# A change to a kernel

A Trainium2 kernel in raw Bass. Each change is traced through the code before it is run; then its result is given, and at the end why.

## The inputs

The reference program's inputs, by name, type and shape:

~~~text
x: float32 [16, 512, 128]
adj: int32 [16, 512, 512]
L0_gnn_W: float32 [128, 128]
L0_gnn_a_1: float32 [128, 1]
L0_gnn_a_2: float32 [128, 1]
L0_gnn_a_12: float32 [128, 128]
L0_gnn_W_1: float32 [128, 128]
L0_gnn_W_2: float32 [128, 128]
L0_ffn_gate_w: float32 [128, 16]
L0_ffn_gate_b: float32 [16]
L0_ffn_w1: float32 [16, 128, 256]
L0_ffn_b1: float32 [16, 256]
L0_ffn_w2: float32 [16, 256, 128]
L0_ffn_b2: float32 [16, 128]
L0_ffn_gamma: float32 [128]
L0_ffn_beta: float32 [128]
~~~

## The kernel

This version passes the check below. Parts that the changes do not touch are left out, as marked.

~~~python
from contextlib import ExitStack
import concourse.bass as bass
from concourse import mybir
F32 = mybir.dt.float32
BF16 = mybir.dt.bfloat16
I32 = mybir.dt.int32
U32 = mybir.dt.uint32
ALU = mybir.AluOpType
ACT = mybir.ActivationFunctionType
AX_X = mybir.AxisListType.X
P = 128
ALPHA = 0.2
NEG_INF = -9e15
EPS = 1e-5
FAR = float(1 << 20)
def graph_attention_and_routed_experts(nc, x, adj, W, a_1, a_2, a_12, W_1, W_2, gate_w, gate_b, w1, b1, w2, b2,
                                       gamma, beta, out):
    G, N, D = x.shape
    TPG = N // P
    TILES = G * TPG
    TOK = G * N
    E, _, F = w1.shape
    FC = F // P
    K = 2
    assert D == P and N == 512 and FC == 2 and E == 16
    META = 2
# ... lines 27 to 36 stand in the diff
        def sb(name, shape, dt=F32):
            return ctx.enter_context(nc.sbuf_tensor(name, shape, dt))
        def sem(name):
            return ctx.enter_context(nc.semaphore(name))
        bank = [ctx.enter_context(nc.psum_tensor(f"bank{i}", [P, 512], F32)) for i in range(8)]
        ident = sb("ident", [P, P])
        ident_bf = sb("ident_bf", [P, P], BF16)
        ones_bf = sb("ones_bf", [P, P], BF16)
        before_bf = sb("before_bf", [P, P], BF16)
# ... lines 46 to 48 left out
        half = sb("half", [P, 2 * TPG])
# ... lines 50 to 59 left out
        u2 = sb("u2", [P, 1])
        W21 = sb("W21", [P, 2 * D])
        gate_sb = sb("gate_sb", [P, E])
        gate_bias = sb("gate_bias", [P, E])
        w1_sb = sb("w1_sb", [P, E * F])
        w2_sb = sb("w2_sb", [P, E * FC * D])
        b1_rows = sb("b1_rows", [E * FC, P])
        b1_cols = sb("b1_cols", [P, E * FC])
# ... lines 68 to 70 left out
        x_sb = sb("x_sb", [P, TILES, D])
        xn_all = sb("xn_all", [P, TILES, D])
        token2 = sb("token2", [P, TILES])
        ay4 = sb("ay4", [P, TILES])
# ... lines 75 to 88 stand in the diff
        rinv = sb("rinv", [P, TPG])
        bn = sb("bn", [P, 2 * TPG, 6])
        mv = sb("mv", [P, 2 * TPG, 2])
        var_eps = sb("var_eps", [P, 2 * TPG])
        rstd = sb("rstd", [P, 2 * TPG])
        row = sb("row", [P, TPG, ROW])
        row_out = sb("row_out", [P, TPG, ROW])
        slots = sb("slots", [P, TPG, K], U32)
        x2T = sb("x2T", [P, N])
# ... lines 98 to 102 left out
        member = sb("member", [P, TPG, E], BF16)
        base = sb("base", [P, E])
        place = sb("place", [P, TPG, E])
# ... lines 106 to 109 left out
        ntile_i = sb("ntile_i", [P, E], I32)
        PADC = 8
        scan = [sb(f"scan{i}", [P, PADC + E]) for i in range(2)]
        passed = sb("passed", [P, XT, E])
        expert_of = sb("expert_of", [P, XT])
        start_of = sb("start_of", [P, XT])
# ... lines 116 to 146 stand in the diff
        s_pv, s_z, s_zneg, s_e = sem("pv_done"), sem("z_made"), sem("zneg_made"), sem("elu_exp_made")
        s_zs = sem("z_steps")
        s_x2t, s_x2t_sb = sem("x2T_done"), sem("x2T_copied")
        s_gate = sem("gate_steps")
        s_member, s_rank, s_slot = sem("member_made"), sem("rank_done"), sem("slots_made")
        s_bin = sem("rows_in_bins")
        s_tab, s_tab_done, s_pad = sem("table_steps"), sem("table_made"), sem("padding_written")
# ... lines 154 to 160 stand in the diff
        s_yy = [sem(f"results_loaded_{u}") for u in range(2)]
        s_fin, s_fmv, s_frs, s_fn, s_fo = sem("final_steps"), sem("final_var"), sem("final_rstd"), sem("final_scaled"), sem("final_made")
        s_out = [sem(f"out_stored_{u}") for u in range(2)]
        s_settled = {name: sem(f"waited_{name}") for name in ("Pool", "DVE")}
        def wait_for(eng, s, value):
            if not isinstance(value, int) or value > 0:
                eng.wait_ge(s, value)
        def settle(eng):
            eng.sem_inc(s_settled[eng.engine.name], 1)
# ... lines 170 to 174 left out
        class Steps:
            def __init__(self, eng, s, turn, each):
                self.eng, self.s, self.turn, self.each, self.n = eng, s, turn, each, 0
            def did(self, ins):
                ins.then_inc(self.s, 1)
                self.n += 1
            def wait(self):
                self.eng.wait_ge(self.s, self.turn * self.each + self.n)
# ... lines 183 to 193 stand in the diff
        named = [0]
        def int_registers(eng, table, at, n, high):
            named[0] += 1
            regs = [eng.alloc_register(f"{table.name}_{named[0]}_{i}") for i in range(n)]
            eng.reg_load(regs, table[0:1, bass.ds(at, n)] if not isinstance(at, int) else table[0:1, at:at + n])
            out = [nc.s_assert_within(eng.snap(r), 0, high, skip_runtime_bounds_check_because="made from counts")
                   for r in regs]
            return out, regs
        def free_registers(eng, regs):
# ... lines 203 to 211 stand in the diff
            x_v = x.rearrange("g (i p) d -> g p i d", p=P)
            adj_v = adj.rearrange("g (i p) j -> g p i j", p=P)
            sp.dma_start(x_sb[:, 0:TPG, :], x_v[0]).then_inc(s_x, 16)
            sp.dma_start(adj_sb[:, :, :], adj_v[0]).then_inc(s_adj, 16)
            sp.wait_ge(s_x, 16)
            sp.dma_start(x_sb[:, TPG:2 * TPG, :], x_v[1]).then_inc(s_x, 16)
            def load_adj(g):
                sp.wait_ge(s_mask, g)
                src = adj_v[g] if isinstance(g, int) else adj_v[bass.ds(g, 1)].rearrange("a p i j -> p (a i) j")
                sp.dma_start(adj_sb[:, :, :], src).then_inc(s_adj, 16)
            with sp.Fori(1, G - 1) as g:
                load_adj(g)
                sp.wait_ge(s_x, 16 * g + 16)
                sp.dma_start(x_sb[:, bass.ds((g + 1) * TPG, TPG), :],
                             x_v[bass.ds(g + 1, 1)].rearrange("a p i d -> p (a i) d")).then_inc(s_x, 16)
# ... lines 227 to 231 left out
            for e0 in range(0, E, 8):
                at, regs = int_registers(sp, base_i, e0, 8, PAD_ROW)
                for e in range(8):
                    sp.dma_start(bins[bass.ds(at[e], P), :], pad_rows[:, :]).then_inc(s_pad, 16)
                free_registers(sp, regs)
            sp.wait_ge(s_pad, 16 * E)
            sp.wait_ge(s_tab_done, 1)
            sp.wait_ge(s_bin, 16 * K * TILES)
            def loads(k):
                at, regs = int_registers(sp, first_row_i, k * TU, TU, PAD_ROW)
                for u in range(TU):
                    t = k * TU + u
                    wait_for(sp, s_tx, t - TU + 1)
                    wait_for(sp, s_y, t - TU + 1)
                    sp.dma_start(xg[:, u, :], bins[bass.ds(at[u], P), :]).then_inc(s_xg[u], 16)
# ... lines 247 to 250 left out
            for u in range(TU):
                sp.wait_ge(s_sc[u], 16 * TURNS)
            res_v = results.rearrange("(g i p k) d -> g p i (k d)", g=G, p=P, k=K)
            out_v = out.rearrange("g (i p) d -> g p i d", p=P)
            def load_results(h, b):
# ... lines 256 to 258 left out
                sp.dma_start(yy[:, b, :, :], src).then_inc(s_yy[b], 16)
            def store(h, b):
# ... lines 261 to 263 left out
                sp.dma_start(dst, outn[:, b, :, :]).then_inc(s_out[b], 16)
# ... lines 265 to 272 left out
            for b in range(2):
                sp.wait_ge(s_out[b], 16 * (G // 2))
        @block.gpsimd
        def _(pool):
# ... lines 277 to 291 left out
            nc.gpsimd.iota(bin_start[:, :], [[BIN, E]], base=0, channel_multiplier=0,
                           allow_small_or_imprecise_dtypes=True)
            nc.gpsimd.iota(base[:, :], [[BIN, E]], base=0, channel_multiplier=0,
                           allow_small_or_imprecise_dtypes=True)
            nc.gpsimd.iota(tile_no[:, :], [[1, XT]], base=0, channel_multiplier=0,
# ... lines 297 to 312 stand in the diff
                settle(pool)
                for i in range(TPG):
                    for j in range(K):
# ... lines 316 to 326 stand in the diff
                    pool.wait_ge(s_y, k * TU + u + 1)
                    settle(pool)
                    nc.gpsimd.indirect_dma_start(results, bass.IndirectOffsetOnAxis(ap=dest[:, u:u + 1], axis=0),
                                                 y[:, u, :], None, bounds_check=TOK * K - 1,
                                                 oob_is_err=False).then_inc(s_sc[u], 16)
            with pool.Fori(0, TURNS) as k:
                scatter_results(k)
            def final_rstd(g):
# ... lines 335 to 342 stand in the diff
        @block.scalar
        def _(act):
            def bcast(v, n):
# ... lines 346 to 351 left out
            act.dma_start(w1_sb[:, :].rearrange("p (e f) -> p e f", e=E), w1.rearrange("e p f -> p e f")).then_inc(s_late, 16)
# ... lines 353 to 358 left out
            def pt_copy(k, i):
# ... lines 360 to 362 left out
                nc.scalar.copy(probT[:, 0, :], bank[2][:, :]).then_inc(s_pta, 1)
            def relu(k, i):
                act.wait_ge(s_s, k * TPG + i + 1)
                if i == 0:
                    act.wait_ge(s_ay, k + 1)
# ... lines 368 to 373 left out
            def body(k):
                if has(k, 0):
                    act.wait_ge(s_ft, k + 1)
                    wait_for(act, s_hv, 2 * k)
                    nc.scalar.copy(featT[:, :], bank[4][:, :]).then_inc(s_ft_sb, 1)
                    act.wait_ge(s_qt, k + 1)
                    wait_for(act, s_s, k * TPG)
                    nc.scalar.activation(qT[:, :], bank[5][:, :], ACT.Identity, bias=u1[:, :]).then_inc(s_qt_sb, 1)
                if has(k, 1):
                    pt_copy(k, 0)
                if has(k, 0):
# ... lines 385 to 390 stand in the diff
                    exps(k, 1)
                    relu(k, 2)
                    relu(k, 3)
# ... lines 394 to 400 stand in the diff
                    exps(k, 3)
                    for pair in range(2):
                        act.wait_ge(s_hv, 2 * k + pair + 1)
                        if pair == 0:
                            wait_for(act, s_z, k)
                        nc.scalar.copy(vh[:, 2 * pair:2 * pair + 2, :].rearrange("p a b -> p (a b)"),
                                       bank[4 + pair][:, :]).then_inc(s_hv_sb, 1)
                if has(k, 1):
                    act.wait_ge(s_zneg, k)
                    nc.scalar.activation(zneg[:, :, :], zneg[:, :, :], ACT.Exp).then_inc(s_e, 1)
            act.wait_ge(s_wt_sb, 4)
            turns(act, body)
            act.wait_ge(s_gate, G * GATE_STEPS)
            nc.scalar.activation(wexp[:, :], gap[:, :], ACT.Exp).then_inc(s_gap, 1)
            def x_copy(t, u):
                act.wait_ge(s_tx, t + 1)
# ... lines 417 to 429 stand in the diff
            with act.Fori(1, TURNS - 1) as k:
                ffn(k)
            ffn(TURNS - 1, last=True)
        @block.tensor
        def _(pe):
            mm = nc.tensor.matmul
# ... lines 436 to 439 left out
            nc.tensor.transpose(bank[0][:, 2 * P:2 * P + E * FC], b1_rows[:, :], ident[0:E * FC, 0:E * FC]).then_inc(s_wt, 1)
# ... lines 441 to 443 left out
            mm(bank[1][:, D + 1:D + 2], WT[:, :], a2_sb[:, :], start=True, stop=True).then_inc(s_wt, 1)
            pe.wait_ge(s_wt_sb, 6)
            mm(bank[2][:, 0:D], WT[:, :], C_sb[:, :], start=True, stop=True).then_inc(s_wt, 1)
            pe.wait_ge(s_wt_sb, 7)
            def prob_transposes(k, i):
# ... lines 449 to 451 left out
                for c in range(TPG):
                    last = nc.tensor.transpose(bank[2 + i % 2][:, c * P:(c + 1) * P], prob[:, i, c * P:(c + 1) * P],
                                               ident[:, :])
                last.then_inc(s_pt, 1)
            def scores(k, i):
# ... lines 457 to 461 left out
                mm(bank[i % 2][:, :], qT[:, i * P:(i + 1) * P], featT[:, :], start=False, stop=True).then_inc(s_s, 1)
            def values(k, i):
# ... lines 464 to 467 left out
                for c in range(TPG):
                    last = mm(bank[6][:, i * P:(i + 1) * P], probT[:, i % 2, c * P:(c + 1) * P], vh[:, c, 0:D],
                              start=(c == 0), stop=(c == TPG - 1))
                last.then_inc(s_pv, 1)
            def body(k):
                if has(k, 0):
                    pe.wait_ge(s_feat, k + 1)
                    wait_for(pe, s_hv_sb, 2 * k - 1)
# ... lines 476 to 521 stand in the diff
                                  W21[:, :], start=True, stop=True)
                        if i % 2:
                            last.then_inc(s_hv, 1)
            turns(pe, body)
            pe.wait_ge(s_late, 16 * 5)
            pe.wait_ge(s_tab_done, 1)
            def x_transpose(t, k, u):
# ... lines 529 to 564 stand in the diff
            ffn(0, first=True)
            with pe.Fori(1, TURNS - 1) as k:
                ffn(k)
            ffn(TURNS - 1, last=True)
        @block.vector
        def _(dve):
# ... lines 571 to 582 left out
            def xt(k, i):
                t = k * TPG + i
                return x_sb[:, t, :] if isinstance(t, int) else x_sb[:, bass.ds(t, 1), :].rearrange("p a d -> p (a d)")
            def xg_of(k):
                return x_sb[:, k * TPG:(k + 1) * TPG, :] if isinstance(k, int) else x_sb[:, bass.ds(k * TPG, TPG), :]
            def mask(k):
                dve.wait_ge(s_adj, 16 * (k + 1))
                wait_for(dve, s_s, k * TPG)
                V.tensor_scalar(no_edge[:, :, :], adj_sb[:, :, :], 0.0, NEG_INF, ALU.is_le, ALU.mult).then_inc(s_mask, 1)
            def stats(k, o, s_stats, s_made):
                settle(dve)
                for i in range(TPG):
                    last = V.bn_stats(bn[:, o + i, :], xt(k, i))
                last.then_inc(s_stats, 1)
                dve.wait_ge(s_stats, k + 1)
                settle(dve)
                for i in range(TPG):
                    last = V.bn_aggr(mv[:, o + i, :], bn[:, o + i, :])
                last.then_inc(s_made, 1)
            V.memset(mv[:, :, :], 1.0).then_inc(s_bn, 1)
            dve.wait_ge(s_bn, 1)
# ... lines 604 to 623 stand in the diff
                        wait_for(dve, s_pt, (k - 1) * TPG + i + 1)
                        settle(dve)
                        V.tensor_tensor_reduce(prob[:, i, :], bank[i % 2][:, :], relu4[:, i % 2, :], -ALPHA, 3e38,
                                               ALU.add, ALU.min, row_min[:, i:i + 1]).then_inc(s_em, 1)
                    if has(k, 1) and i % 2 == 0:
                        n = (k - 1) * TPG + i + 1
# ... lines 630 to 637 stand in the diff
                    zs.did(V.reciprocal(rinv[:, :], tiles_of(row_sum, k - 1)))
                    zs.wait()
                    dve.wait_ge(s_pv, k * TPG)
                    for i in range(TPG):
                        last = V.scalar_tensor_tensor(out=z[:, i, :], in0=bank[6][:, i * P:(i + 1) * P],
                                                      scalar=rinv[:, i:i + 1], in1=vh[:, i, D:2 * D], op0=ALU.mult,
                                                      op1=ALU.add)
# ... lines 645 to 658 stand in the diff
                    zs.did(V.scalar_tensor_tensor(out=xg_of(k - 1), in0=zneg[:, :, :], scalar=-1.0, in1=z[:, :, :],
                                                  op0=ALU.add, op1=ALU.add))
# ... lines 661 to 675 stand in the diff
                        last = V.tensor_scalar(row[:, i, 0:D], xt(k - 1, i), mv[:, TPG + i, 0:1],
                                               rstd[:, TPG + i:TPG + i + 1], ALU.subtract, ALU.mult)
# ... lines 678 to 683 stand in the diff
                settle(dve)
                for i in range(TPG):
                    last = V.max(top[:, i, :], logit[:, i, :])
                s.did(last)
                s.wait()
                settle(dve)
                for i in range(TPG):
                    V.max_index(top_no[:, i, :], top[:, i, :], logit[:, i, :])
                s.did(V.tensor_tensor(tiles_of(gap, g), top[:, :, 1:2].rearrange("p a b -> p (a b)"),
                                      top[:, :, 0:1].rearrange("p a b -> p (a b)"), ALU.subtract))
                s.wait()
                s.did(V.tensor_copy(chosen[:, :, :], top_no[:, :, 0:K]))
                s.wait()
                V.tensor_copy(row[:, :, D:D + 1].rearrange("p a b -> p (a b)"), tiles_of(token2, g))
                V.tensor_copy(row[:, :, D + 1:D + 2], chosen[:, :, 0:1])
                s.did(V.tensor_tensor(onehot[:, :, :],
                                      expert_no[:, :].rearrange("p (a e) -> p a e", a=1).to_broadcast((P, TPG * K, E)),
                                      chosen[:, :, :].rearrange("p a b -> p (a b)").rearrange("p (a b) -> p a b", b=1).to_broadcast((P, TPG * K, E)),
                                      ALU.is_equal))
                s.wait()
                oh = onehot[:, :, :].rearrange("p (a k) e -> p a k e", k=K)
                V.tensor_tensor(member[:, :, :], oh[:, :, 0, :], oh[:, :, 1, :], ALU.add).then_inc(s_member, 1)
                s.end()
# ... lines 707 to 722 stand in the diff
                s.end()
            dve.wait_ge(s_const, 1)
            turns(dve, body)
            tb = Steps(dve, s_tab, 0, 999)
            dve.wait_ge(s_slots, G * SLOT_STEPS)
            tb.did(V.tensor_copy(base_i[:, :], base[:, :]))
            tb.did(V.tensor_tensor(cnt[:, :], base[:, :], bin_start[:, :], ALU.subtract))
            tb.wait()
# ... lines 731 to 733 left out
            tb.wait()
            tb.did(V.tensor_scalar(ntile_i[:, :], cnt_i[:, :], 7, None, ALU.logical_shift_right))
            tb.wait()
            tb.did(V.tensor_copy(scan[0][:, PADC:], ntile_i[:, :]))
            for n, by in enumerate((1, 2, 4, 8)):
                tb.wait()
                a, b = scan[n % 2], scan[1 - n % 2]
                tb.did(V.tensor_tensor(b[:, PADC:], a[:, PADC:], a[:, PADC - by:PADC + E - by], ALU.add))
            tb.wait()
# ... lines 743 to 745 left out
            tb.wait()
            tb.did(V.tensor_reduce(expert_of[:, :], passed[:, :, :], AX_X, ALU.add))
            tb.wait()
            tb.did(V.tensor_tensor(passed[:, :, :], passed[:, :, :], ends, ALU.mult))
            tb.wait()
# ... lines 751 to 759 stand in the diff
                                          op0=ALU.mult, op1=ALU.add))
            tb.wait()
            V.tensor_scalar(first_row_i[:, :], first_row[:, :], float(PAD_ROW), None, ALU.min).then_inc(s_tab_done, 1)
            dve.wait_ge(s_late, 16 * 5)
            dve.wait_ge(s_tab_done, 1)
            def out_of(t, u, e, tn):
                dve.wait_ge(s_mm2, t + 1)
                wait_for(dve, s_sc[u], 16 * tn)
                V.scalar_tensor_tensor(out=dest[:, u:u + 1], in0=xg[:, u, D + 1:D + 2],
# ... lines 769 to 790 stand in the diff
            with dve.Fori(2, TURNS - 1) as k:
                ffn(k)
            ffn(TURNS - 1, last=True)
            dve.wait_ge(s_gap, 1)
            V.tensor_scalar(wsum[:, :], wexp[:, :], 1.0, None, ALU.add).then_inc(s_w, 1)
# ... lines 796 to 798 left out
            V.tensor_tensor(wt[:, 1, :], wexp[:, :], wt[:, 0, :], ALU.mult).then_inc(s_w, 1)
            dve.wait_ge(s_w, 3)
            def final(h, b):
# ... lines 802 to 804 left out
                for j in range(K):
                    if j:
                        s.wait()
# ... lines 808 to 815 stand in the diff
                        elif j == 0:
                            s.did(ins)
# ... lines 818 to 824 stand in the diff
                    s.did(V.bn_aggr(mv[:, i, :], bn[:, i, :]))
                s.wait()
# ... lines 827 to 836 stand in the diff
                                      beta_all[:, :].rearrange("p (a d) -> p a d", a=1).to_broadcast((P, TPG, D)), ALU.add))
                s.wait()
                V.tensor_tensor(outn[:, b, :, :], outn[:, b, :, :], xg_of(g), ALU.add).then_inc(s_fo, 1)
# ... lines 840 to 862 left out
~~~

## The check

Each version is built for the chip and then run in the instruction-level simulator with its race detector on. The run must end, and the outputs must be finite and agree with the reference within bounds. A version can fail by a data race, a semaphore race, a deadlock, NaN or inf, wrong values, a read of memory that it has not written, or a refusal by the build. The simulator fills memory that was never written with NaN and refuses most reads of bytes that still belong to an earlier tile.

## Change 1, to the kernel above

~~~diff
--- before.py
+++ after.py
@@ -27,10 +27,11 @@
     ROW = D + META
     BIN = TOK + P
     PAD_ROW = E * BIN
-    TU = 4
+    TU = 8
     XT = TOK * K // P + E
     assert XT % TU == 0
     TURNS = XT // TU
+    BEFORE = 2
     bins = nc.dram_tensor("expert_bins", (PAD_ROW + P, ROW), F32, kind="Internal").ap()
     results = nc.dram_tensor("expert_results", (TOK * K, D), F32, kind="Internal").ap()
     with ExitStack() as ctx:
@@ -75,14 +76,19 @@
         row_min = sb("row_min", [P, TPG])
         row_sum = sb("row_sum", [P, TILES])
         gap = sb("gap", [P, TILES])
-        adj_sb = sb("adj_sb", [P, TPG, N], I32)
-        no_edge = sb("no_edge", [P, TPG, N], BF16)
+        with ExitStack() as graph_only:
+            adj_sb = graph_only.enter_context(nc.sbuf_tensor("adj_sb", [P, TPG, N], I32))
+            no_edge = graph_only.enter_context(nc.sbuf_tensor("no_edge", [P, TPG, N], BF16))
+            prob = graph_only.enter_context(nc.sbuf_tensor("prob", [P, TPG, N], F32))
+        yy = sb("yy", [P, 2, TPG, K * D])
+        acc = sb("acc", [P, 2, TPG, D])
+        outn = sb("outn", [P, 2, TPG, D])
+        fill = sb("fill", [P, N])
         feat = sb("feat", [P, TPG, D])
         featT = sb("featT", [P, N])
         qT = sb("qT", [P, N])
         vh = sb("vh", [P, TPG, 2 * D])
         relu4 = sb("relu4", [P, 2, N])
-        prob = sb("prob", [P, TPG, N])
         probT = sb("probT", [P, 2, N])
         z = sb("z", [P, TPG, D])
         zneg = sb("zneg", [P, TPG, D])
@@ -116,31 +122,29 @@
         first_row = sb("first_row", [P, XT])
         first_row_i = sb("first_row_i", [P, XT], I32)
         expert_w = sb("expert_w", [P, XT])
-        expert_i = sb("expert_i", [P, XT + 1], I32)
+        expert_i = sb("expert_i", [P, BEFORE + XT + 1], I32)
         xg = sb("xg", [P, TU, ROW])
         xgT = sb("xgT", [P, 2, P])
-        hid = sb("hid", [P, 2, F])
-        hidT = sb("hidT", [P, 2, F])
+        w1_cur = sb("w1_cur", [P, 4, F])
+        hidT = sb("hidT", [P, 4, F])
         y = sb("y", [P, TU, D])
         dest = sb("dest", [P, TU], U32)
         wexp = sb("wexp", [P, TILES])
         wsum = sb("wsum", [P, TILES])
         wt = sb("wt", [P, K, TILES])
-        yy = sb("yy", [P, 2, TPG, K * D])
-        acc = sb("acc", [P, TPG, D])
-        outn = sb("outn", [P, 2, TPG, D])
         s_early, s_gnn_w, s_late, s_const = sem("early_loaded"), sem("gnn_weights_loaded"), sem("late_loaded"), sem("constants_made")
         s_wt, s_wt_sb = sem("setup_matmul_done"), sem("setup_copied")
         s_x, s_adj = sem("x_loaded"), sem("adj_loaded")
         s_mask = sem("mask_made")
         s_bn, s_bn1, s_bn2 = sem("first_stats_made"), sem("feat_stats_made"), sem("row_stats_made")
-        s_mv1, s_mv2, s_rs = sem("feat_variances_made"), sem("row_variances_made"), sem("rstd_made")
+        s_mv1, s_mv2 = sem("feat_variances_made"), sem("row_variances_made")
+        s_rs1, s_rs2 = sem("feat_rstd_made"), sem("row_rstd_made")
         s_row_out, s_row_kept, s_slots = sem("row_out_copied"), sem("row_kept"), sem("slot_steps")
-        s_pow = sem("rstd_step")
+        s_pow = [sem("feat_rstd_step"), sem("row_rstd_step")]
         s_feat, s_x2n = sem("feat_made"), sem("rows_made")
         s_ft, s_ft_sb = sem("featT_done"), sem("featT_copied")
         s_qt, s_qt_sb = sem("qT_done"), sem("qT_copied")
-        s_small, s_ay = sem("ay_and_logits_done"), sem("ay_copied")
+        s_small, s_ay, s_logit = sem("ay_done"), sem("ay_copied"), sem("logits_done")
         s_hv, s_hv_sb = sem("vh_done"), sem("vh_copied")
         s_s, s_relu, s_em, s_exp = sem("scores_done"), sem("relu_made"), sem("masked_logits_made"), sem("prob_made")
         s_pt, s_pta, s_ptd = sem("probT_done"), sem("probT_even_copied"), sem("probT_odd_copied")
@@ -154,7 +158,7 @@
         s_padrow = sem("pad_tile_written")
         s_xg = [sem(f"tokens_loaded_{u}") for u in range(TU)]
         s_tx, s_xgt = sem("xgT_done"), sem("xgT_copied")
-        s_mm1, s_h, s_ht, s_hr = sem("hidden_done"), sem("hidden_copied"), sem("hiddenT_done"), sem("hidden_relu_made")
+        s_wc, s_mm1, s_hr = sem("w1_copied"), sem("hidden_done"), sem("hidden_relu_made")
         s_mm2, s_y = sem("expert_out_done"), sem("expert_out_made")
         s_sc = [sem(f"results_scattered_{u}") for u in range(TU)]
         s_gap, s_w = sem("gate_exp_made"), sem("weight_steps")
@@ -183,11 +187,11 @@
             def end(self):
                 assert self.n == self.each, (self.n, self.each)
         def turns(eng, body):
-            body(0)
-            body(1)
-            with eng.Fori(2, G - 1) as k:
+            for k in range(3):
                 body(k)
-            for k in range(G - 1, G + 2):
+            with eng.Fori(3, G - 1) as k:
+                body(k)
+            for k in range(G - 1, G + 3):
                 body(k)
         def has(k, back):
             return not isinstance(k, int) or 0 <= k - back < G
@@ -203,9 +207,9 @@
             for r in regs:
                 eng.free_register(r)
         GATE_STEPS, SLOT_STEPS = 5, 2
-        def bin_wait(eng, k):
-            if not isinstance(k, int) or k > 2:
-                eng.wait_ge(s_bin, 16 * K * TPG * (k - 2))
+        def bin_wait(eng, g):
+            if not isinstance(g, int) or g > 0:
+                eng.wait_ge(s_bin, 16 * K * TPG * g)
         block = ctx.enter_context(nc.Block())
         @block.sync
         def _(sp):
@@ -297,16 +301,14 @@
                            allow_small_or_imprecise_dtypes=True)
             nc.gpsimd.iota(token2[:, :], [[K * P, TILES]], base=0, channel_multiplier=K,
                            allow_small_or_imprecise_dtypes=True).then_inc(s_const, 1)
-            def rstds(k):
-                if has(k, -1):
-                    pool.wait_ge(s_mv1, k + 2)
-                if has(k, 1):
-                    pool.wait_ge(s_mv2, k)
+            def rstds(o, n, made, done):
+                pool.wait_ge(made, n)
                 settle(pool)
-                nc.gpsimd.tensor_scalar(var_eps[:, :], mv[:, :, 1:2].rearrange("p a b -> p (a b)"), EPS, None,
-                                        ALU.add).then_inc(s_pow, 1)
-                pool.wait_ge(s_pow, k + 2)
-                nc.gpsimd.tensor_tensor(rstd[:, :], var_eps[:, :], half[:, :], ALU.pow).then_inc(s_rs, 1)
+                nc.gpsimd.tensor_scalar(var_eps[:, o:o + TPG], mv[:, o:o + TPG, 1:2].rearrange("p a b -> p (a b)"), EPS,
+                                        None, ALU.add).then_inc(s_pow[o // TPG], 1)
+                pool.wait_ge(s_pow[o // TPG], n)
+                nc.gpsimd.tensor_tensor(rstd[:, o:o + TPG], var_eps[:, o:o + TPG], half[:, o:o + TPG],
+                                        ALU.pow).then_inc(done, 1)
             def scatter_rows(g):
                 pool.wait_ge(s_slot, g + 1)
                 pool.wait_ge(s_row_out, g + 1)
@@ -316,11 +318,13 @@
                         nc.gpsimd.indirect_dma_start(bins, bass.IndirectOffsetOnAxis(ap=slots[:, i, j:j + 1], axis=0),
                                                      row_out[:, i, :], None).then_inc(s_bin, 16)
             def body(k):
-                if has(k, -1) or has(k, 1):
-                    rstds(k)
-                if has(k, 2):
-                    scatter_rows(k - 2)
-            rstds(-1)
+                if has(k, -1):
+                    rstds(0, k + 2, s_mv1, s_rs1)
+                if has(k, 3):
+                    scatter_rows(k - 3)
+                if has(k, 1):
+                    rstds(TPG, k, s_mv2, s_rs2)
+            rstds(0, 1, s_mv1, s_rs1)
             turns(pool, body)
             def scatter_results(k):
                 for u in range(TU):
@@ -335,8 +339,8 @@
                 pool.wait_ge(s_fmv, g + 1)
                 settle(pool)
                 nc.gpsimd.tensor_scalar(var_eps[:, 0:TPG], mv[:, 0:TPG, 1:2].rearrange("p a b -> p (a b)"), EPS, None,
-                                        ALU.add).then_inc(s_pow, 1)
-                pool.wait_ge(s_pow, g + G + 3)
+                                        ALU.add).then_inc(s_pow[0], 1)
+                pool.wait_ge(s_pow[0], g + G + 1)
                 nc.gpsimd.tensor_tensor(rstd[:, 0:TPG], var_eps[:, 0:TPG], half[:, 0:TPG], ALU.pow).then_inc(s_frs, 1)
             with pool.Fori(0, G) as g:
                 final_rstd(g)
@@ -385,6 +389,9 @@
                     relu(k, 0)
                     relu(k, 1)
                     exps(k, 0)
+                if has(k, 2):
+                    act.wait_ge(s_x2t, k - 1)
+                    nc.scalar.copy(x2T[:, :], bank[7][:, :]).then_inc(s_x2t_sb, 1)
                 if has(k, 1):
                     pt_copy(k, 2)
                 if has(k, 0):
@@ -394,7 +401,7 @@
                     exps(k, 2)
                 if has(k, 2):
                     act.wait_ge(s_member, k - 1)
-                    bin_wait(act, k)
+                    bin_wait(act, k - 2)
                     nc.scalar.copy(row_out[:, :, :], row[:, :, :]).then_inc(s_row_out, 1)
                     nc.scalar.copy(tiles_of(xn_all, k - 2), row[:, :, 0:D]).then_inc(s_row_kept, 1)
                 if has(k, 0):
@@ -417,13 +424,19 @@
                 wait_for(act, s_mm1, t - 1)
                 nc.scalar.copy(xgT[:, u % 2, :], bank[u % 2][:, 0:P]).then_inc(s_xgt, 1)
             def ffn(k, last=False):
+                no, regs = int_registers(act, expert_i, k * TU + BEFORE, TU, E - 1)
                 for u in range(TU):
                     t = k * TU + u
                     act.wait_ge(s_mm1, t + 1)
-                    wait_for(act, s_ht, t - 1)
-                    nc.scalar.copy(hid[:, u % 2, :], bank[2 + u % 2][:, 0:F]).then_inc(s_h, 1)
+                    wait_for(act, s_mm2, t - 3)
+                    for c in range(FC):
+                        r = nc.scalar.activation(hidT[:, u % 4, c * P:(c + 1) * P], bank[2 + u % 2][:, c * P:(c + 1) * P],
+                                                 ACT.Relu, bias=b1_cols[:, bass.ds(no[u] * FC + c, 1)])
+                    r.then_inc(s_hr, 1)
                     if not (last and u + 2 >= TU):
                         x_copy(t + 2, u)
+                free_registers(act, regs)
+            act.wait_ge(s_tab_done, 1)
             x_copy(0, 0)
             x_copy(1, 1)
             ffn(0)
@@ -476,46 +489,45 @@
                     for i in range(TPG):
                         last = nc.tensor.transpose(bank[4][:, i * P:(i + 1) * P], feat[:, i, :], ident[:, :])
                     last.then_inc(s_ft, 1)
-                if has(k, 2):
-                    pe.wait_ge(s_x2n, k - 1)
-                    pe.wait_ge(s_ay, min(k, G) if isinstance(k, int) else k)
-                    wait_for(pe, s_slot, k - 2)
-                    for i in range(TPG):
-                        last = nc.tensor.transpose(bank[7][:, i * P:(i + 1) * P], row[:, i, 0:D], ident[:, :])
-                    last.then_inc(s_x2t, 1)
+                if has(k, 3):
+                    pe.wait_ge(s_member, k - 2)
+                    for a in range(TPG + 1):
+                        o = bank[7][:, E * (a + 1):E * (a + 2)]
+                        for c in range(a):
+                            last = mm(o, ones_bf[:, :], member[:, c, :], start=(c == 0), stop=(a == TPG and c == a - 1))
+                        if a < TPG:
+                            last = mm(o, before_bf[:, :], member[:, a, :], start=(a == 0), stop=True)
+                    last.then_inc(s_rank, 1)
                 if has(k, 0):
                     pe.wait_ge(s_ft_sb, k + 1)
                     wait_for(pe, s_hv_sb, 2 * k)
                     mm(bank[5][:, :], M_sb[:, :], featT[:, :], start=True, stop=True).then_inc(s_qt, 1)
-                if has(k, 0) or has(k, 2):
-                    if has(k, 2):
-                        pe.wait_ge(s_x2t_sb, k - 1)
-                    else:
-                        wait_for(pe, s_ay, k)
-                    if has(k, 0):
-                        for i in range(TPG):
-                            last = mm(bank[7][:, i:i + 1], featT[:, i * P:(i + 1) * P], u2[:, :], start=True, stop=True)
-                    if has(k, 2):
-                        for i in range(TPG):
-                            last = mm(bank[7][:, E * (i + 1):E * (i + 2)], x2T[:, i * P:(i + 1) * P], gate_sb[:, :],
-                                      start=True, stop=True)
+                    wait_for(pe, s_member, k - 2)
+                    wait_for(pe, s_slot, k - 2)
+                    wait_for(pe, s_ay, k)
+                    for i in range(TPG):
+                        last = mm(bank[7][:, i:i + 1], featT[:, i * P:(i + 1) * P], u2[:, :], start=True, stop=True)
                     last.then_inc(s_small, 1)
                 for i in range(TPG):
                     if has(k, 1):
                         prob_transposes(k, i)
                     if has(k, 0):
                         scores(k, i)
+                    if i == 2 and has(k, 2):
+                        pe.wait_ge(s_x2t_sb, k - 1)
+                        for c in range(TPG):
+                            last = mm(bank[7][:, E * (c + 1):E * (c + 2)], x2T[:, c * P:(c + 1) * P], gate_sb[:, :],
+                                      start=True, stop=True)
+                        last.then_inc(s_logit, 1)
                     if has(k, 1):
                         values(k, i)
                     if i == 1 and has(k, 2):
-                        pe.wait_ge(s_member, k - 1)
-                        for a in range(TPG + 1):
-                            o = bank[7][:, E * a:E * (a + 1)]
-                            for c in range(a):
-                                last = mm(o, ones_bf[:, :], member[:, c, :], start=(c == 0), stop=(a == TPG and c == a - 1))
-                            if a < TPG:
-                                last = mm(o, before_bf[:, :], member[:, a, :], start=(a == 0), stop=True)
-                        last.then_inc(s_rank, 1)
+                        pe.wait_ge(s_x2n, k - 1)
+                        pe.wait_ge(s_ay, min(k + 1, G) if isinstance(k, int) else k + 1)
+                        wait_for(pe, s_slot, k - 2)
+                        for c in range(TPG):
+                            last = nc.tensor.transpose(bank[7][:, c * P:(c + 1) * P], row[:, c, 0:D], ident[:, :])
+                        last.then_inc(s_x2t, 1)
                 if has(k, 0):
                     for i in range(TPG):
                         last = mm(bank[4 + i // 2][:, (i % 2) * 2 * D:(i % 2 + 1) * 2 * D], featT[:, i * P:(i + 1) * P],
@@ -529,36 +541,33 @@
                 pe.wait_ge(s_xg[u], 16 * (k + 1))
                 nc.tensor.transpose(bank[u % 2][:, 0:P], xg[:, u, 0:D], ident[:, :]).then_inc(s_tx, 1)
             def ffn(k, first=False, last=False):
-                no, regs = int_registers(pe, expert_i, k * TU, TU + 1, E - 1)
+                no, regs = int_registers(pe, expert_i, k * TU, TU + BEFORE, E - 1)
                 for u in range(TU):
                     t = k * TU + u
                     pe.wait_ge(s_xgt, t + 1)
-                    wait_for(pe, s_h, t - 1)
-                    mm(bank[2 + u % 2][:, 0:F], xgT[:, u % 2, :], w1_sb[:, bass.ds(no[u + 1] * F, F)], start=True,
-                       stop=True).then_inc(s_mm1, 1)
-                    if not (first and u == 0):
-                        second(t - 1, (u + 1) % 2, no[u])
-                    if not (last and u + 2 >= TU):
-                        v = (u + 2) % TU
-                        if u + 2 < TU:
-                            x_transpose(t + 2, k, v)
-                        else:
-                            x_transpose(t + 2, k + 1, v)
-                    pe.wait_ge(s_h, t + 1)
+                    pe.wait_ge(s_wc, t + 1)
                     wait_for(pe, s_hr, t - 1)
                     for c in range(FC):
-                        tr = nc.tensor.transpose(bank[4 + u % 2][:, c * P:(c + 1) * P], hid[:, u % 2, c * P:(c + 1) * P],
-                                                 ident[:, :])
-                    tr.then_inc(s_ht, 1)
+                        m1 = mm(bank[2 + u % 2][:, c * P:(c + 1) * P], w1_cur[:, u % 4, c * P:(c + 1) * P],
+                                xgT[:, u % 2, :], start=True, stop=True)
+                    m1.then_inc(s_mm1, 1)
+                    if not (first and u < BEFORE):
+                        second(t - BEFORE, (u - BEFORE) % 4, no[u])
+                    if not (last and u + 2 >= TU):
+                        if u + 2 < TU:
+                            x_transpose(t + 2, k, u + 2)
+                        else:
+                            x_transpose(t + 2, k + 1, u + 2 - TU)
                 if last:
-                    second(TURNS * TU - 1, (TU - 1) % 2, no[TU])
+                    for u in range(BEFORE):
+                        second(TURNS * TU - BEFORE + u, (TU - BEFORE + u) % 4, no[TU + u])
                 free_registers(pe, regs)
             def second(t, b, e):
                 pe.wait_ge(s_hr, t + 1)
                 wait_for(pe, s_y, t - 1)
                 for c in range(FC):
-                    m2 = mm(bank[6 + b][:, 0:D], hidT[:, b, c * P:(c + 1) * P], w2_sb[:, bass.ds((e * FC + c) * D, D)],
-                            start=(c == 0), stop=(c == FC - 1))
+                    m2 = mm(bank[6 + b % 2][:, 0:D], hidT[:, b, c * P:(c + 1) * P],
+                            w2_sb[:, bass.ds((e * FC + c) * D, D)], start=(c == 0), stop=(c == FC - 1))
                 m2.then_inc(s_mm2, 1)
             x_transpose(0, 0, 0)
             x_transpose(1, 0, 1)
@@ -604,20 +613,16 @@
             dve.wait_ge(s_x, 16)
             stats(0, 0, s_bn1, s_mv1)
             mask(0)
-            dve.wait_ge(s_rs, 1)
+            dve.wait_ge(s_rs1, 1)
             for i in range(TPG):
                 ins = V.tensor_scalar(feat[:, i, :], xt(0, i), mv[:, i, 0:1], rstd[:, i:i + 1], ALU.subtract, ALU.mult)
             ins.then_inc(s_feat, 1)
             def body(k):
-                if has(k, 2):
-                    dve.wait_ge(s_x2t, k - 1)
-                    V.tensor_copy(x2T[:, :], bank[7][:, :]).then_inc(s_x2t_sb, 1)
-                if has(k, 0) or has(k, 2):
+                if has(k, 0):
                     dve.wait_ge(s_small, k + 1)
-                if has(k, 0):
                     V.tensor_scalar(tiles_of(ay4, k), bank[7][:, 0:TPG], 4.0, None, ALU.mult).then_inc(s_ay, 1)
-                if has(k, 2):
-                    gate(k - 2)
+                if has(k, 3):
+                    slot(k - 3)
                 for i in range(TPG):
                     if has(k, 0):
                         dve.wait_ge(s_relu, k * TPG + i + 1)
@@ -630,8 +635,18 @@
                         dve.wait_ge(s_pt, n + 1)
                         wait_for(dve, s_pv, n - 1)
                         V.tensor_copy(probT[:, 1, :], bank[3][:, :]).then_inc(s_ptd, 1)
-                    if has(k, 2) and i == 1:
-                        slot(k - 2)
+                    if i == 0 and has(k, -1):
+                        dve.wait_ge(s_x, 16 * (k + 2))
+                        stats(k + 1, 0, s_bn1, s_mv1)
+                    if i == 2 and has(k, -1):
+                        dve.wait_ge(s_rs1, k + 2)
+                        dve.wait_ge(s_ft, k + 1)
+                        for c in range(TPG):
+                            last = V.tensor_scalar(feat[:, c, :], xt(k + 1, c), mv[:, c, 0:1], rstd[:, c:c + 1],
+                                                   ALU.subtract, ALU.mult)
+                        last.then_inc(s_feat, 1)
+                    if i == 2 and has(k, 2):
+                        gate(k - 2)
                 if has(k, 1):
                     zs = Steps(dve, s_zs, k - 1, 3)
                     dve.wait_ge(s_exp, k * TPG)
@@ -645,14 +660,10 @@
                     last.then_inc(s_z, 1)
                     dve.wait_ge(s_z, k)
                     V.tensor_scalar(zneg[:, :, :], z[:, :, :], 0.0, None, ALU.min).then_inc(s_zneg, 1)
-                    zs.did(V.scalar_tensor_tensor(out=z[:, :, :].rearrange("p a b -> p (a b)"),
-                                                  in0=z[:, :, :].rearrange("p a b -> p (a b)"), scalar=0.0,
-                                                  in1=xg_of(k - 1).rearrange("p a b -> p (a b)"), op0=ALU.max, op1=ALU.add))
+                    zs.did(V.scalar_tensor_tensor(out=z[:, :, :], in0=z[:, :, :], scalar=0.0, in1=xg_of(k - 1),
+                                                  op0=ALU.max, op1=ALU.add))
                 if has(k, -1):
                     mask(k + 1)
-                if has(k, -1):
-                    dve.wait_ge(s_x, 16 * (k + 2))
-                    stats(k + 1, 0, s_bn1, s_mv1)
                 if has(k, 1):
                     dve.wait_ge(s_e, k)
                     zs.wait()
@@ -661,15 +672,7 @@
                     zs.wait()
                     zs.end()
                     stats(k - 1, TPG, s_bn2, s_mv2)
-                if has(k, -1) or has(k, 1):
-                    dve.wait_ge(s_rs, k + 2)
-                if has(k, -1):
-                    dve.wait_ge(s_ft, k + 1)
-                    for i in range(TPG):
-                        last = V.tensor_scalar(feat[:, i, :], xt(k + 1, i), mv[:, i, 0:1], rstd[:, i:i + 1],
-                                               ALU.subtract, ALU.mult)
-                    last.then_inc(s_feat, 1)
-                if has(k, 1):
+                    dve.wait_ge(s_rs2, k)
                     wait_for(dve, s_row_out, k - 1)
                     wait_for(dve, s_row_kept, k - 1)
                     for i in range(TPG):
@@ -678,6 +681,7 @@
                     last.then_inc(s_x2n, 1)
             def gate(g):
                 s = Steps(dve, s_gate, g, GATE_STEPS)
+                dve.wait_ge(s_logit, g + 1)
                 s.did(V.tensor_tensor(logit[:, :, :], bank[7][:, E:E + TPG * E].rearrange("p (a e) -> p a e", a=TPG),
                                       gate_bias[:, :].rearrange("p (a e) -> p a e", a=1).to_broadcast((P, TPG, E)), ALU.add))
                 s.wait()
@@ -707,16 +711,16 @@
             def slot(g):
                 s = Steps(dve, s_slots, g, SLOT_STEPS)
                 dve.wait_ge(s_rank, g + 1)
-                s.did(V.tensor_tensor(place[:, :, :], bank[7][:, 0:TPG * E].rearrange("p (a e) -> p a e", a=TPG),
+                s.did(V.tensor_tensor(place[:, :, :], bank[7][:, E:(TPG + 1) * E].rearrange("p (a e) -> p a e", a=TPG),
                                       base[:, :].rearrange("p (a e) -> p a e", a=1).to_broadcast((P, TPG, E)), ALU.add))
                 s.wait()
                 for j in range(K):
                     V.tensor_tensor(picked[:, :, :].rearrange("p (a k) e -> p a k e", k=K)[:, :, j, :],
                                           onehot[:, :, :].rearrange("p (a k) e -> p a k e", k=K)[:, :, j, :],
                                           place[:, :, :], ALU.mult)
-                s.did(V.tensor_tensor(base[:, :], base[:, :], bank[7][:, TPG * E:(TPG + 1) * E], ALU.add))
-                s.wait()
-                bin_wait(dve, g + 2)
+                s.did(V.tensor_tensor(base[:, :], base[:, :], bank[7][:, (TPG + 1) * E:(TPG + 2) * E], ALU.add))
+                s.wait()
+                bin_wait(dve, g)
                 with nc.allow_low_precision(reason="summed in float32; row numbers are whole"):
                     V.tensor_reduce(slots[:, :, :].rearrange("p a k -> p (a k)"), picked[:, :, :], AX_X,
                                     ALU.add).then_inc(s_slot, 1)
@@ -751,9 +755,10 @@
             tb.did(V.tensor_reduce(start_of[:, :], passed[:, :, :], AX_X, ALU.max))
             tb.did(V.tensor_scalar(expert_w[:, :], expert_of[:, :], float(E - 1), None, ALU.min))
             tb.did(V.tensor_scalar(first_row[:, :], expert_of[:, :], float(BIN), None, ALU.mult))
-            tb.did(V.memset(expert_i[:, 0:1], 0))
-            tb.wait()
-            tb.did(V.tensor_copy(expert_i[:, 1:], expert_w[:, :]))
+            tb.did(V.memset(expert_i[:, 0:BEFORE], 0))
+            tb.did(V.memset(expert_i[:, BEFORE + XT:], 0))
+            tb.wait()
+            tb.did(V.tensor_copy(expert_i[:, BEFORE:BEFORE + XT], expert_w[:, :]))
             tb.did(V.tensor_tensor(start_of[:, :], tile_no[:, :], start_of[:, :], ALU.subtract))
             tb.wait()
             tb.did(V.scalar_tensor_tensor(out=first_row[:, :], in0=start_of[:, :], scalar=float(P), in1=first_row[:, :],
@@ -769,22 +774,24 @@
                                        scalar=expert_of[:, t:t + 1] if isinstance(t, int) else expert_of[:, bass.ds(t, 1)],
                                        in1=xg[:, u, D:D + 1], op0=ALU.not_equal, op1=ALU.add)
                 V.tensor_tensor(y[:, u, :], bank[6 + u % 2][:, 0:D], b2_all[:, bass.ds(e * D, D)], ALU.add).then_inc(s_y, 1)
+            def w1_copy(t, u, e):
+                wait_for(dve, s_mm1, t - 3)
+                V.tensor_copy(w1_cur[:, u % 4, :], w1_sb[:, bass.ds(e * F, F)]).then_inc(s_wc, 1)
             def ffn(k, first=False, last=False):
-                no, regs = int_registers(dve, expert_i, k * TU, TU + 1, E - 1)
+                no, regs = int_registers(dve, expert_i, k * TU, BEFORE + TU + 1, E - 1)
                 for u in range(TU):
                     t = k * TU + u
-                    dve.wait_ge(s_ht, t + 1)
-                    wait_for(dve, s_mm2, t - 1)
-                    for c in range(FC):
-                        r = V.tensor_scalar(hidT[:, u % 2, c * P:(c + 1) * P], bank[4 + u % 2][:, c * P:(c + 1) * P],
-                                            b1_cols[:, bass.ds(no[u + 1] * FC + c, 1)], 0.0, ALU.add, ALU.max)
-                    r.then_inc(s_hr, 1)
-                    if u:
-                        out_of(t - 1, u - 1, no[u], k)
+                    if first and u == 0:
+                        w1_copy(0, 0, no[BEFORE])
+                    if not (last and u == TU - 1):
+                        w1_copy(t + 1, u + 1, no[BEFORE + u + 1])
+                    if u >= BEFORE:
+                        out_of(t - BEFORE, u - BEFORE, no[u], k)
                     elif not first:
-                        out_of(t - 1, TU - 1, no[0], k - 1)
+                        out_of(t - BEFORE, TU - BEFORE + u, no[u], k - 1)
                 if last:
-                    out_of(TURNS * TU - 1, TU - 1, no[TU], TURNS - 1)
+                    for u in range(BEFORE):
+                        out_of(TURNS * TU - BEFORE + u, TU - BEFORE + u, no[TU + u], TURNS - 1)
                 free_registers(dve, regs)
             ffn(0, first=True)
             ffn(1)
@@ -808,8 +815,8 @@
                     for i in range(TPG):
                         t = g * TPG + i
                         wc = wt[:, j, t:t + 1] if isinstance(t, int) else wt[:, j, bass.ds(t, 1)]
-                        prev = acc[:, i, :] if j else (xn_all[:, t, :] if isinstance(t, int) else xn_all[:, bass.ds(t, 1), :].rearrange("p a d -> p (a d)"))
-                        ins = V.scalar_tensor_tensor(out=acc[:, i, :], in0=yy[:, b, i, j * D:(j + 1) * D], scalar=wc,
+                        prev = acc[:, 0, i, :] if j else (xn_all[:, t, :] if isinstance(t, int) else xn_all[:, bass.ds(t, 1), :].rearrange("p a d -> p (a d)"))
+                        ins = V.scalar_tensor_tensor(out=acc[:, 0, i, :], in0=yy[:, b, i, j * D:(j + 1) * D], scalar=wc,
                                                      in1=prev, op0=ALU.mult, op1=ALU.add)
                         if j == K - 1 and i == TPG - 1:
                             ins.then_inc(s_fn, 1)
@@ -818,7 +825,7 @@
                 dve.wait_ge(s_fn, g + 1)
                 settle(dve)
                 for i in range(TPG):
-                    s.did(V.bn_stats(bn[:, i, :], acc[:, i, :]))
+                    s.did(V.bn_stats(bn[:, i, :], acc[:, 0, i, :]))
                 s.wait()
                 settle(dve)
                 for i in range(TPG):
@@ -827,10 +834,10 @@
                 V.memset(bn[:, 0, 0:1], 0.0).then_inc(s_fmv, 1)
                 dve.wait_ge(s_frs, g + 1)
                 for i in range(TPG):
-                    s.did(V.tensor_scalar(acc[:, i, :], acc[:, i, :], mv[:, i, 0:1], rstd[:, i:i + 1], ALU.subtract, ALU.mult))
+                    s.did(V.tensor_scalar(acc[:, 0, i, :], acc[:, 0, i, :], mv[:, i, 0:1], rstd[:, i:i + 1], ALU.subtract, ALU.mult))
                 s.wait()
                 wait_for(dve, s_out[b], 16 * h)
-                s.did(V.tensor_tensor(outn[:, b, :, :], acc[:, :, :],
+                s.did(V.tensor_tensor(outn[:, b, :, :], acc[:, 0, :, :],
                                       gamma_all[:, :].rearrange("p (a d) -> p a d", a=1).to_broadcast((P, TPG, D)), ALU.mult))
                 s.wait()
                 s.did(V.tensor_tensor(outn[:, b, :, :], outn[:, b, :, :],
~~~

### Trace

1. The hunks in order.
- TU goes 4→8 and BEFORE=2 is added.
- adj_sb, no_edge and prob move into a nested stack that closes. yy, acc, outn and fill follow it.
- expert_i grows, w1_cur replaces hid, and hidT gets 4 slots. Rstd semaphores are split, and s_logit and s_wc are new.
- turns becomes static 0..2, a loop 3..G-2, then static G-1..G+2. bin_wait now takes a group.
- Pool: split rstds, rows scattered at k-3.
- ACT: x2T copy, row_out wait, fused relu with b1_cols.
- PE: rank(k-3) first, then ay(k) in bank 7, x2T transposes after i=1, logits at i=2. The expert loop runs two tiles behind.
- DVE: slot(k-3) after ay, stats at i=0, feat and gate at i=2, w1_copy, out_of two behind. acc is indexed [:, 0].

2. Overlay sizes per partition.
- The closed stack holds adj_sb 4·512·4=8192, no_edge 4096 and prob 8192, in all 20480 B.
- What follows is yy 2·4·256·4=8192, acc 4096, outn 4096 and fill 2048, in all 18432 B. feat (2048 B) comes next.
- If freed space is handed out again in order, feat occupies bytes 18432..20480 of the region, which is prob[:, 3, :].

3. Would that overlap be a race?
- In DVE body k, feat(k+1) is written at i=2. Just before it, the branch `i % 2 == 0` waits s_pt ≥ n+1 with n=(k-1)·4+3. At k=1 that is 4, so PE has already transposed prob(0,3).
- The later PE read of feat(1) in body 1 waits s_hv_sb ≥ 1. ACT increments that after exps(0,3) in its program, so it follows the prob(0,3) writes.
- Most pairs are therefore ordered, yet the content of feat(1) would be replaced by prob(0,3). Under that placement this is a wrong-value fault. The allocator's placement is not printed, so it stays conditional.

4. Bank 7 order in PE body k.
- With has(k, 3), `pe.wait_ge(s_member, k - 2)` comes before the rank matmuls, then s_rank. Columns E*(a+1) to E*(a+2) run 16..96 for a=0..4, and slot reads E..5E and 5E..6E, which match.
- With has(k, 0) PE then runs `wait_for(pe, s_member, k - 2)`, `wait_for(pe, s_slot, k - 2)` and `wait_for(pe, s_ay, k)`. After them come the four ay matmuls with `last.then_inc(s_small, 1)`.

5. DVE body k starts with `if has(k, 0): dve.wait_ge(s_small, k + 1)` and the ay4 write. Only afterwards does `if has(k, 3): slot(k - 3)` run. slot(g) ends with `ALU.add).then_inc(s_slot, 1)`, so slot(k-3) raises s_slot to k-2. No other printed line increments s_slot.

6. First trips by hand.
- k=0: wait_for gets -2 and skips. s_small becomes 1 and DVE passes.
- k=1: the value is -1, skipped, and s_small becomes 2.
- k=2: the value is 0, skipped, and s_small becomes 3. gate(0) runs at DVE i=2 after logits(0) and raises s_member to 1. DVE does not run slot, since has(2, 3) is false.
- k=3: PE sees s_member ≥ 1, does rank(0), then waits s_slot ≥ 1. s_slot is 0. DVE body 3 waits s_small ≥ 4, and that fourth increment lies behind PE's wait. slot(0), the only way to s_slot=1, lies behind DVE's wait.

7. Can anything open the cycle?
- Is slot(0) reached elsewhere? Its only call is in body at k-3.
- Is has(3, 0) false? For a loop register has returns True. For an int it needs G>3. The printed turns runs bodies 0..2 and then starts again at G-1, so each k is visited once only for G≥4, where body 3 has group 3.
- Could queue lookahead help? The DVE queue is strict FIFO by the Trainium skill's TensorE page, so slot(0) does not pass the s_small wait. That page's PE exception is only LDWEIGHTS pulled ahead, while MATMULs stay in order.

The cycle holds on every schedule.

8. Is k=3 reached?
- Body 2: x2T waits s_x2n ≥ 1 (DVE body 1) and s_ay ≥ 3, given by ay(2) early in DVE body 2. ACT copies x2T after exps(k,0), PE passes s_x2t_sb, and s_logit feeds gate(0).
- The DVE i=2 feat step waits s_rs1 ≥ k+2. Pool's rstds(0, k+2) needs only s_mv1, raised by stats at i=0. Body 3's Pool work starts with that same step before scatter_rows, so Pool blocks nothing earlier.
- row_out(0) in ACT waits s_member ≥ 1 and s_bin at 0.

The run gets to k=3.

9. The expert phase, briefly.
- expert_i has 2+XT+1 entries. The last DVE load reads k·8 .. k·8+11, ending at XT-8+11=XT+3 exclusive, inside the tensor. Both ends are memset.
- w1_copy(t+1) waits s_mm1 ≥ t-2, so the 4-slot reuse is covered. hidT slot t%4 waits s_mm2 ≥ t-3, and second(t-4) made that count.
- ACT reads bank 2/3 after s_mm1, and PE rewrites after s_hr ≥ t-1. These places close.

10. Weighing. The overlay in steps 2 and 3 would show up only when outputs are compared, or possibly as a flagged pair, and it rests on placement. The cycle between s_slot and s_small at k=3 is independent of memory placement and certain, and it stops the run before any output exists. The forecast is a hang in the fourth graph turn, with PE on s_slot ≥ 1 and DVE on s_small ≥ 4.

Verdict before the run: it deadlocks (chance of passing: 3 in 100).

### Result

The version failed with a data race.

~~~text
RaceCondition: Single-core race (core 0)
WRITE(prob) without proper synchronization with prior op WRITE(feat) which is DVE instruction #37, but this WRITE is only synchronized with DVE instructions through #34.
Prior Instruction I-2950 : DVE TensorScalarPtr wait:S[featT_done]>=1 out=[dt.float32@feat_set:[[512, 128], [1, 128]]] in=[dt.float32@x_sb_set+512:[[8192, 128], [1, 128]], dt.float32@mv_set:[[16, 128], [1, 1]], dt.float32@rstd_set:[[8, 128], [1, 1]]] op0=AluOpType.subtract reverse0=False op1=AluOpType.mult reverse1=False apply_transpose=False is_tensor_scalar_addr=False is_scalar_tensor_tensor=False is_tensor_tensor_scan=False negate_second_output=False 
Current Instruction I-2956 : DVE TENSOR_TENSOR_REDUCE_ADD_MIN out=[dt.float32@prob_set+1536:[[2048, 128], [1, 512]], dt.float32@row_min_set+3:[[4, 128], [1, 1]]] in=[dt.float32@bank1_set:[[512, 128], [1, 512]], dt.float32@relu4_set+512:[[1024, 128], [1, 512]], 300000000000000000000000000000000000000, -0.2] isa_opcode=174 verify=True op_name=TENSOR_TENSOR_REDUCE_ADD_MIN rd1_en=True subdim=0 shape=CustomDveShape.TTSS imm2=0.0 row=1 perf_max=0 stateful=False 
~~~

## Trying a fix

Step 2's placement is real: `prob_set+1536` starts `prob[:, 3, :]`, whose 2048 bytes `feat` shares; DVE knows only #34, not feat's #37. `fill` needs 2048 bytes more. Step 6's cycle stands behind it; `slot` before `s_small` breaks it and keeps PE's `s_slot` guard on bank 7.

~~~diff
--- before.py
+++ after.py
@@ -84,5 +84,5 @@
         acc = sb("acc", [P, 2, TPG, D])
         outn = sb("outn", [P, 2, TPG, D])
-        fill = sb("fill", [P, N])
+        fill = sb("fill", [P, 2 * N])
         feat = sb("feat", [P, TPG, D])
         featT = sb("featT", [P, N])
@@ -619,9 +619,9 @@
             ins.then_inc(s_feat, 1)
             def body(k):
+                if has(k, 3):
+                    slot(k - 3)
                 if has(k, 0):
                     dve.wait_ge(s_small, k + 1)
                     V.tensor_scalar(tiles_of(ay4, k), bank[7][:, 0:TPG], 4.0, None, ALU.mult).then_inc(s_ay, 1)
-                if has(k, 3):
-                    slot(k - 3)
                 for i in range(TPG):
                     if has(k, 0):
~~~

The overlay becomes 8192+4096+4096+4096 = 20480 bytes, so `feat` starts beyond `prob`. The extra 2048 bytes fit in what the overlay saved. `slot(k - 3)` needs only the rank that PE issues before its `s_slot` wait, and the scatters of earlier turns, so both engines pass k=3. The remaining risk is a further race or a wrong value in the later graph turns or the expert phase, which no run has reached. Chance of passing: 82 in 100.

The patched version passed the check.

The pass shows that with both hunks the check finds no race and all turns end; the patched version was not run on a chip. The first hunk cures the overlap. The second removes a cycle recounted on paper; no run tested either hunk alone. The patch gives up 2048 B. No other printed place needs mending.

## Why change 1 failed

The check wants the writes of two VectorE instructions to the same bytes ordered by a wait or an explicit drain, direct or through other engines, even though one engine issues both; the message reports that this order is missing. In body 0 nothing printed supplies it: `settle(dve)` is only an increment, and `wait_for(dve, s_pt, (k - 1) * TPG + i + 1)` gets 0 at i=3 and is skipped. Before the change feat and prob were separate live allocations, so the pair shared no bytes and needed no wait.

A chip would be harmed. The Trainium skill's TensorE page makes VectorE strict FIFO, so the prob write is issued after feat. Even with a wait between them, prob would replace all 512 floats of feat(1) before PE's body 1 transposes read it. Separate bytes cure this.

The second rule is for the cycle, which was not run by itself: a wait that holds back an increment must not need work that its consumer does after waiting for that increment.

The trace in hindsight. The forecast was wrong. Step 3 tested the order mainly against PE and ACT. It saw that prob(0,3) would replace feat(1), but did not ask whether a wait stands between the feat write and the neighbouring DVE write, `V.tensor_tensor_reduce(prob[:, i, :], ...)` at i=3 of body 0. The s_pt wait it cited is under `has(k, 1)`, so it is absent in body 0, where the pair first meets. It set the fault aside as dependent on placement, though the stack had been closed on purpose before the next allocations.

Step 10 assumed that the overlap would show "only when outputs are compared, or possibly as a flagged pair" and put it below a stop at k=3. The detector runs throughout, and body 0 comes before body 3. Step 8's "The run gets to k=3" fails for the same reason, and so does step 10's claim that the cycle "stops the run before any output exists": the race stopped it first.

The deadlock of steps 5 to 7 holds on paper, but no run reached it. The patched version does not have it.

To carry over. Where a closed allocation stack lets later buffers reuse its bytes, add up both sides in bytes, and for any buffer still on the old bytes check every pair of accesses with a write in it, from the first turn on and same-engine pairs included. Check also that neither buffer is written while the other's content is still needed. Rank faults by the turn in which they are met.
